# Masked attention, output projection and a routed expert feed-forward layer

A Trainium2 kernel in raw Bass, and a series of changes to it. Each change is traced through the code, then its result is given.

`build` runs three phases: `project_and_attend`, `route`, which projects the attention output, adds the input, normalises the sum and picks tokens for experts, and `experts`, which computes the expert layers and adds the residual. Each phase is a block of per-engine programs ordered against one another by semaphore counts. In `experts` the tensor engine runs `KD` = 4 passes of eight `gather` sets and one `layer_one`, while the scalar and vector engines empty the PSUM banks into `wide` and the vector engine accumulates `inner`. The sync queue refills `raw`, `f1` and the four `f2` pieces, the last three of which reuse `x0`, `raw[:, 0]` and `f1[:, 0]` once their readers are done. Then `make`, `keep`, `turn`, `combine` and `keep_sum` produce output tiles that gpsimd adds to `x2` and the sync queue stores.

## The inputs

The reference program's inputs, by name, type and shape:

~~~text
x: float32 [4, 1024, 512]
ctx_1024: float32 [4, 1024, 512]
L0_xattn_Wq: float32 [512, 512]
L0_xattn_Wk: float32 [512, 512]
L0_xattn_Wv: float32 [512, 512]
L0_xattn_bv: float32 [512]
L0_xattn_Wo: float32 [512, 512]
L0_xattn_bo: float32 [512]
L0_ffn_controller: float32 [512, 32, 4]
L0_ffn_f1: float32 [512, 32, 4, 32]
L0_ffn_bias: float32 [32, 4, 32]
L0_ffn_f2: float32 [32, 4, 32, 512]
~~~

## The kernel

This version passes the check below. Parts that the changes do not touch are left out, as marked.

~~~python
from contextlib import ExitStack
import concourse.bass as bass
from concourse import mybir
F32 = mybir.dt.float32
F32R = mybir.dt.float32r
BF16 = mybir.dt.bfloat16
ALU = mybir.AluOpType
ACT = mybir.ActivationFunctionType
AX = mybir.AxisListType
P = 128
B, S, D = 4, 1024, 512
H, HD = 16, 32
HG = 4
NG = H // HG
T = B * S
CH = 512
NCH = T // CH
KD = D // P
TT = CH // P
E, ES = 32, 4
NE = E * ES
F = 32
GT = E
NGR = T // GT
E4 = NE // 4
EPS = 1e-5
SCALE = float(HD) ** -0.5
MASKED = -1e30
SLOTS = 3
class Plan:
    pass
def scratch(nc):
    m = Plan()
    m.q_hi = nc.dram_tensor("q_hi", (NG, P, T), F32).ap()
    m.q_lo = nc.dram_tensor("q_lo", (NG, P, T), F32).ap()
    m.k_hi = nc.dram_tensor("k_hi", (NG, P, T), F32).ap()
    m.k_lo = nc.dram_tensor("k_lo", (NG, P, T), F32).ap()
    m.mean_rstd = nc.dram_tensor("mean_rstd_rows", (NCH, TT, 2, P), F32).ap()
    m.v = nc.dram_tensor("v_rows", (T, D), F32).ap()
    m.o = nc.dram_tensor("o_t", (NG, P, T), F32).ap()
    m.pick = nc.dram_tensor("pick_rows", (T // P, NE, P), F32).ap()
    m.x2 = nc.dram_tensor("x_mid", (T, D), F32).ap()
    m.xn = nc.dram_tensor("x_mid_norm", (T, D), F32).ap()
    return m
def held(eng, value):
    return value if isinstance(value, int) else eng.snap(value)
def project_and_attend(nc, a, m):
    NIT = B * NG
    ST = S // P
    R = 3 * HD
    NB = CH // 32
    LOADS = 10 * 16
    STEPS = [(0, 0), (0, 3), (0, 1), (0, 2)] + [(1, j) for j in (4, 0, 5, 1, 6, 2, 7, 3)]
    NS = len(STEPS)
    SPAN = [(max(CH * sh, P * j), CH * (sh + 1) - max(CH * sh, P * j)) for sh, j in STEPS]
    TOGETHER = [CH // w if w <= CH // 2 else 1 for _, w in SPAN]
    UNITS = [HG // n for n in TOGETHER]
    UNIT0 = [sum(UNITS[:k]) for k in range(NS + 1)]
    DIAG = [k for k, (sh, j) in enumerate(STEPS) if P * j >= CH * sh]
    CHUNKS = [(h, i, 0, (i + 1) * P, True) for h in range(HG) for i in range(ST // 2)]
    EARLY = len(CHUNKS)
# ... lines 62 to 65 left out
    NC = len(CHUNKS)
    TRIED = [sum(c[3] for c in CHUNKS[:n] if c[4]) for n in range(NC + 1)]
    GROUPS = [[k, k + 1] for k in range(0, NS, 2)]
    SLOTS_P = 4
    MASK0 = {k: sum(UNITS[i] for i in DIAG[:n]) for n, k in enumerate(DIAG)}
    MASKS = sum(UNITS[k] for k in DIAG)
    FULL = [k for k, (sh, j) in enumerate(STEPS) if P * j < CH * sh]
    JOINS = len(FULL) - 1
    FULL_AFTER = {6: 1, 8: 2, 10: 3}
    FETCH = 4
    INVERSIONS = {1: 1, 3: 0}
    TURN_SLOT = 2
# ... lines 78 to 82 left out
    def weight(n):
        return 0.23 + CHUNKS[n][3] / 960
# ... lines 85 to 95 left out
    PER, EARLY_AT = shares()
    TAKES = [PER] * (NIT - 1) + [[0] * len(GROUPS)]
# ... lines 98 to 102 left out
    SPOTS = [(c, at) for c in range(3, NCH - 1) for at in (0, 1, 4, 5, 6, 7, 8, 9, 10, 11)] + [(NCH - 1, at) for at in range(8)]
    assert len(SPOTS) == NC
    OURS = {spot: n for n, spot in enumerate(SPOTS)}
    TURN_AT = SPOTS[EARLY + 1]
    AHEAD = [(k, h) for k in GROUPS[0] for h in range(HG)]
    RINGS = {}
    with ExitStack() as ctx:
        def sb(name, shape, dt):
            return ctx.enter_context(nc.sbuf_tensor(name, shape, dt))
        def put(name, shape, dt, offset):
            return nc.alloc_sbuf_tensor_at(name, shape, dt, offset=offset)
        def sem(name):
            return ctx.enter_context(nc.semaphore(name))
# ... lines 116 to 153 left out
        TILE = KD * CH * 4
# ... lines 155 to 182 left out
        bank = ctx.enter_context(nc.psum_tensor("p2_bank", [P, 8, 512], F32))
        SR, MR = 3, 3
        SB, MX, OB, DB = 0, 3, 6, 7
        VB, FB, KB = 0, 2, 4
# ... lines 187 to 246 left out
        GPC = 12
        APC = 8
        CHAIN = 8
        HALVES = [slice(0, KD // 2), slice(KD // 2, KD)]
        ring = []
        first_ring = []
        def place(kind, n):
            RINGS[kind, n] = (MX + len(ring) % MR, ring[-MR] if len(ring) >= MR else None)
            ring.append((kind, n))
        def place_first(kind, n):
            RINGS[kind, n] = (FB + len(first_ring) % 2, first_ring[-2] if len(first_ring) >= 2 else None)
            first_ring.append((kind, n))
# ... lines 259 to 283 left out
        def fetch_v(eng, it):
            src = m.v.rearrange("(b t p) (g n) -> b g p t n", b=B, p=P, g=NG)[it // NG, it % NG]
            eng.dma_start(vt[it % SLOTS][:], src).then_inc(loaded[it % SLOTS], 16)
# ... lines 287 to 292 left out
        with nc.Block() as block:
# ... lines 294 to 312 left out
                def store(it, half):
                    sp.wait_ge(divided, it * 2 + half + 1)
                    sp.dma_start(m.o.rearrange("g p (b s) -> b g p s", b=B)[it // NG, it % NG][:, half * CH:(half + 1) * CH],
                                 o_n[:, half]).then_inc(o_stored[half], 16)
# ... lines 317 to 382 left out
            def _(pool):
                pool.wait_ge(w_lo_done, 2)
                pool.wait_ge(piece_lo, 2 * KD)
                pool.memset(ks[0][R:R + 1].bitcast(F32), 1.0).then_inc(row_ready, 1)
                pool.wait_ge(chain, (NCH - 1) * CHAIN + 1)
                pool.wait_ge(c_lo_done, NCH - 1)
                pool.memset(ks[1][R:R + 1].bitcast(F32), 1.0).then_inc(row_ready, 1)
                pool.wait_ge(filled, NCH * GPC)
                pool.memset(ks[2][R:R + 1].bitcast(F32), 1.0).then_inc(row_ready, 1)
                pool.wait_ge(row_ready, SLOTS)
                pool.wait_ge(const_in, 48)
                def mask(it, k):
                    e0, m = ident[:, 0:1], TOGETHER[k]
                    for u in range(UNITS[k]):
                        pool.wait_ge(exp_done, it * UNIT0[NS] + UNIT0[k] + u + 1)
                        if STEPS[k][1] == 0:
                            pool.tensor_tensor(pt[:, k % SLOTS_P, u, 0:1], e0, e0, ALU.mult)
                            part = pt[:, k % SLOTS_P, u, 1:P]
                            pool.affine_select(part, part, [[1, P - 1]], ALU.is_ge, 0.0, base=0,
                                               channel_multiplier=-1).then_inc(masked, 1)
                        else:
                            part = pt[:, k % SLOTS_P, u * m:(u + 1) * m, 0:P]
                            pool.affine_select(part, part, [[0, m], [1, P]], ALU.is_ge, 0.0, base=-1,
                                               channel_multiplier=-1).then_inc(masked, 1)
                def join(it, n):
                    if n == 1 and it > 0:
                        pool.wait_ge(step_done, it * NS)
                    for h in range(HG):
                        pool.wait_ge(exp_done, it * UNIT0[NS] + UNIT0[FULL[n]] + h + 1)
                        if n > 1:
                            pool.wait_ge(joined, (it * JOINS + n - 2) * HG + h + 1)
                        first = pt[:, FULL[0] % SLOTS_P, h] if n == 1 else p_sum[:, h]
                        pool.tensor_tensor(p_sum[:, h], first, pt[:, FULL[n] % SLOTS_P, h], ALU.add).then_inc(joined, 1)
                def divide(it, half):
                    pool.wait_ge(spread, it * 2 + half + 1)
                    pool.wait_ge(o_read, (it * 2 + half) * 2 + 2)
                    if it > 0:
                        pool.wait_ge(o_stored[half], it * 16)
                    pool.tensor_tensor(o_n[:, half], o_sb[:, half], r_sb[:, half], ALU.mult).then_inc(divided, 1)
                for it in range(NIT):
                    for k in DIAG:
                        mask(it, k)
                        if k in (4, 8):
                            half = 1 if k == 4 else 0
                            if it - half >= 0:
                                divide(it - half, half)
                        if k in FULL_AFTER:
                            join(it, FULL_AFTER[k])
                divide(NIT - 1, 1)
            @block.vector
            def _(dve):
                def link(c, n, ins):
                    ins.then_inc(chain, 1)
                    dve.wait_ge(chain, c * CHAIN + n)
# ... lines 437 to 469 left out
                def weight_lo(n, i):
                    dve.wait_ge(w_hi_done, n + 1)
                    dve.tensor_tensor(w_lo[i][:], w_raw[:, i], w_hi[:, i].bitcast(F32),
                                      ALU.subtract).then_inc(w_lo_done, 1)
# ... lines 474 to 484 left out
                def maximum(n):
# ... lines 486 to 491 left out
                    dve.wait_ge(mx_filled, n + 1)
                    to = mx_e if c < EARLY else mx_ab[:, int(t0 > 0)]
                    col = h * (ST // 2) + i % (ST // 2)
                    got = bank[:, RINGS["chunk", n][0], 0:w]
                    if diag:
                        scrap = tried[:, TRIED[c]:TRIED[c] + w]
                        if it == 0:
                            scrap = tried0[:, n % 4, 0:w]
                            if n >= 4:
                                dve.wait_ge(mx_read, n - 3)
                        dve.tensor_tensor_reduce(scrap, got, ban0[:] if i == 0 else ban[:, CH - w:CH],
                                                 1.0, -3e38, ALU.add, ALU.max, to[:, col:col + 1]).then_inc(mx_read, 1)
                    else:
                        dve.tensor_reduce(to[:, col:col + 1], got, AX.X, ALU.max).then_inc(mx_read, 1)
                    if c == NC - 1:
# ... lines 507 to 582 left out
            def _(act):
                def weight_hi(i):
                    act.wait_ge(w_in[i], 16)
                    act.copy(w_hi[:, i], w_raw[:, i]).then_inc(w_hi_done, 1)
                def chunk_sd(c):
                    act.wait_ge(chain, c * CHAIN + 3)
                    act.activation(sd[:], ve[:], ACT.Sqrt).then_inc(sd_ready, 1)
# ... lines 590 to 596 left out
                def take(it, half):
# ... lines 598 to 600 left out
                    act.copy(o_sb[:, half], bank[:, OB]).then_inc(o_read, 1)
                    act.wait_ge(step_done, it * NS + (4 if half == 0 else NS))
                    act.copy(d_sb[:, half], bank[:, DB]).then_inc(o_read, 1)
                def exponential(it, k, u):
# ... lines 605 to 670 left out
            def _(pe):
# ... lines 672 to 690 left out
                def turn(t):
                    it, late = t // 2, t % 2
                    if late:
                        pe.wait_ge(mx_ready, it + 1)
                    else:
                        pe.wait_ge(mx_read, it * NC + EARLY)
                    to = reuse("turn", t)
                    pe.transpose(bank[0:HG * ST // 2, to, 0:P], (mx_l if late else mx_e)[:], ident[:]).then_inc(mx_turned, 1)
                def score(it, k, h):
                    slot, (sh, j), m = it % SLOTS, STEPS[k], TOGETHER[k]
# ... lines 701 to 703 left out
                    if h == 0 and k in (0, 4):
                        pe.wait_ge(m_placed, 16 * (2 * it + (1 if k == 0 else 2)))
                    if n >= SR and h % m == 0:
                        pe.wait_ge(exp_done, n - SR + 1)
# ... lines 708 to 711 left out
                def values(it, k):
# ... lines 713 to 720 left out
                    for h in range(HG):
                        if k in DIAG:
                            pe.wait_ge(masked, it * MASKS + MASK0[k] + h // TOGETHER[k] + 1)
                        else:
                            pe.wait_ge(exp_done, it * UNIT0[NS] + UNIT0[k] + h + 1)
                        mm = pe.matmul(bank[h * HD:(h + 1) * HD, OB, c0:c0 + w], vt[it % SLOTS][:, j, h * HD:(h + 1) * HD],
# ... lines 727 to 732 left out
                def sums(it, k):
                    c0, w = SPAN[k][0] - CH * STEPS[k][0], SPAN[k][1]
                    for h in range(HG):
                        if k == FULL[-1]:
                            pe.wait_ge(joined, (it * JOINS + JOINS - 1) * HG + h + 1)
                        of = p_sum[:, h] if k == FULL[-1] else pt[:, k % SLOTS_P, h, 0:w]
                        mm = pe.matmul(bank[h * HD:(h + 1) * HD, DB, c0:c0 + w], ones[:], of,
                                       start=(k in (0, 4)), stop=(k in (3, NS - 1)),
                                       tile_position=(0, h * HD), skip_group_check=True)
                    mm.then_inc(step_done, 1)
                def full_width(it, g):
                    if g == EARLY_AT and it + 1 < NIT:
                        turn(2 * it + 2)
                    at, nxt = (it, GROUPS[g + 1]) if g + 1 < len(GROUPS) else (it + 1, GROUPS[0]) if it + 1 < NIT else (it, [])
                    ahead = [(k, h) for k in nxt for h in range(HG)]
                    n = BEFORE[it, g]
# ... lines 749 to 773 left out
                def body(c, first, last, spots):
                    if first:
# ... lines 776 to 779 left out
                        pe.wait_ge(w_lo_done, 1)
                    else:
                        pe.wait_ge(c_lo_done, c)
                        for g in range(NG):
# ... lines 784 to 828 left out
def route(nc, a, m, keep):
    NT = T // P
    GQ = P // GT
    CHAIN = 7
    XR = 3
    MID, END = 2, 3
    with ExitStack() as ctx:
        def sb(name, shape, dt):
            return ctx.enter_context(nc.sbuf_tensor(name, shape, dt))
        def sem(name):
            return ctx.enter_context(nc.semaphore(name))
        wo_raw = sb("wo_raw", [P, KD, D], F32)
        wo_hi = sb("wo_hi", [P, KD, D], F32R)
        wo_lo = sb("wo_lo", [P, KD, D], F32R)
        ctl = sb("ctl", [P, KD, NE], F32)
        bo_row = sb("bo_row", [P, D], F32)
        ident = sb("ident3", [P, P], F32)
# ... lines 846 to 863 left out
        bank = ctx.enter_context(nc.psum_tensor("p3_bank", [P, 8, 512], F32))
        A, TB, LB, DB = 0, 2, 4, 6
# ... lines 866 to 889 left out
        f1_early = sem("f1_early")
        f1_src = a.f1.rearrange("(k p) (e f) -> k p (e f)", p=P, f=F)
        o_src = m.o.rearrange("g p (i s) -> i p g s", s=P)
        x_src = a.x.rearrange("b s d -> (b s) d").rearrange("(i p) d -> i p d", p=P)
        x2_dst = m.x2.rearrange("(i p) d -> i p d", p=P)
        xn_dst = m.xn.rearrange("(i p) d -> i p d", p=P)
        with nc.Block() as block:
            @block.sync
            def _(sp):
                sp.dma_start(wo_raw[:], a.wo_t.rearrange("(k p) n -> p k n", p=P)).then_inc(const_in, 16)
                def load_o(i):
                    if i >= XR:
                        sp.wait_ge(o_lo_done, i - XR + 1)
                    sp.dma_start(o_raw[:, i % XR], o_src[i]).then_inc(o_loaded[i % XR], 16)
                def load_x(i):
                    if i >= XR:
                        sp.wait_ge(x2_done, i - XR + 1)
                    sp.dma_start(xb[:, i % XR], x_src[i]).then_inc(x_loaded[i % XR], 16)
                def second_quarter(h):
                    n = NT // 2
                    for u in range(XR):
                        sp.wait_ge(xn_stored[u], 16 * len(range(u, (h + 1) * n, XR)))
                    if h == 1:
                        sp.wait_ge(keep.raw_in, 16)
                    sp.dma_start(keep.raw[:, 1, h * n * P:(h + 1) * n * P].rearrange("p (i d) -> p i d", d=P),
                                 m.xn.rearrange("(i p) (k d) -> k p i d", p=P, d=P)[1, :, h * n:(h + 1) * n]).then_inc(keep.raw_in, 16)
                load_o(0)
                load_x(0)
                for dst, src in ((bo_row[:], a.bo.unsqueeze(0).broadcast_to([P, D])),
                                 (ident[:], a.ident), (ctl[:], a.controller.rearrange("(k p) n -> p k n", p=P)),
                                 (tie[:], a.tie_row.unsqueeze(0).broadcast_to([P, GT]))):
                    sp.dma_start(dst, src).then_inc(const_in, 16)
                for i in range(1, XR):
                    load_o(i)
                    load_x(i)
                for s in range(NT + END):
                    if s + XR < NT:
                        load_o(s + XR)
                    if 0 < s <= NT:
                        sp.wait_ge(x2_done, s)
                        sp.dma_start(x2_dst[s - 1], x2[:, (s - 1) % XR]).then_inc(x2_stored[(s - 1) % XR], 16)
                        if s - 1 + XR < NT:
                            load_x(s - 1 + XR)
                    if s >= END:
                        sp.wait_ge(pick_t_done, s - END + 1)
                        sp.dma_start(m.pick[s - END], pick_t[:, (s - END) % XR]).then_inc(pick_stored[(s - END) % XR], 16)
                    if 0 < s <= NT:
                        sp.wait_ge(xn_done, s)
                        sp.dma_start(xn_dst[s - 1], xn[:, (s - 1) % XR]).then_inc(xn_stored[(s - 1) % XR], 16)
                    if s == 1:
                        sp.dma_start(keep.f1[:, 0], f1_src[0]).then_inc(f1_early, 16)
                        sp.dma_start(keep.f1[:, 1], f1_src[1]).then_inc(f1_early, 16)
                        sp.dma_start(keep.bias[:], a.bias_col).then_inc(f1_early, 16)
                    if s == NT * 3 // 4:
                        second_quarter(0)
                second_quarter(1)
                sp.wait_ge(f1_early, 48)
                for u in range(XR):
                    n = len(range(u, NT, XR))
                    sp.wait_ge(x2_stored[u], 16 * n)
                    sp.wait_ge(xn_stored[u], 16 * n)
                    sp.wait_ge(pick_stored[u], 16 * n)
            @block.gpsimd
            def _(pool):
                pool.wait_ge(const_in, 16 * 5)
                for i in range(NT):
                    pool.wait_ge(o_hi_done, i + 1)
                    if i >= XR:
                        pool.wait_ge(attended, i - XR + 1)
                    pool.tensor_tensor(o_lo[:, i % XR], o_raw[:, i % XR], o_hi[:, i % XR].bitcast(F32),
                                       ALU.subtract).then_inc(o_lo_done, 1)
                    pool.wait_ge(x_loaded[i % XR], (i // XR) * 16 + 16)
                    pool.tensor_tensor(xb[:, i % XR], xb[:, i % XR], bo_row[:], ALU.add).then_inc(xb_done, 1)
            @block.scalar
            def _(act):
                act.wait_ge(const_in, 16 * 5)
                act.copy(wo_hi[:], wo_raw[:]).then_inc(wo_split, 1)
                def o_part(i):
                    act.wait_ge(o_loaded[i % XR], (i // XR) * 16 + 16)
                    if i >= XR:
                        act.wait_ge(attended, i - XR + 1)
                    act.copy(o_hi[:, i % XR], o_raw[:, i % XR]).then_inc(o_hi_done, 1)
                o_part(0)
                o_part(1)
                for s in range(NT + END):
                    mid, end = s - MID, s - END
                    if 0 < s <= NT:
                        act.wait_ge(chain, (s - 1) * CHAIN + 3)
                        act.activation(sd[:], ve[:], ACT.Sqrt).then_inc(sd_done, 1)
                    if 0 <= mid < NT:
                        act.wait_ge(turned, mid + 1)
                        if mid >= 2:
                            act.wait_ge(routed, mid - 1)
                        act.copy(xn_t[:, mid % 2], bank[:, TB + mid % 2]).then_inc(xn_t_done, 1)
                    if 0 < s <= NT:
                        act.wait_ge(xn_done, s)
                        act.copy(keep.x0[:, s - 1], xn[:, (s - 1) % XR, 0:P]).then_inc(x0_done, 1)
                    if s + 2 < NT:
                        o_part(s + 2)
                    if 0 <= end:
                        act.wait_ge(pick_turned, end + 1)
                        act.copy(keep.pick_tok[:, end], bank[:, DB + end % 2, 0:NE]).then_inc(pick_kept, 1)
            @block.vector
            def _(dve):
# ... lines 994 to 996 left out
                def link(i, n, ins):
                    ins.then_inc(chain, 1)
                    dve.wait_ge(chain, i * CHAIN + n)
# ... lines 1000 to 1028 left out
                def spread(i):
                    dve.wait_ge(x2_done, i + 1)
                    dve.bn_stats(stats[:], x2[:, i % XR]).then_inc(chain, 1)
                def moments(i):
                    dve.wait_ge(chain, i * CHAIN + 1)
                    dve.bn_aggr(mv[:], stats[:]).then_inc(chain, 1)
# ... lines 1035 to 1038 left out
                def apply(i):
# ... lines 1040 to 1047 left out
                    dve.tensor_scalar(xn[:, i % XR], x2[:, i % XR], mv[:, 0:1], rstd[:], ALU.subtract,
                                      ALU.mult).then_inc(xn_done, 1)
                for s in range(NT + MID):
                    old = s - MID
                    if s < NT:
                        add_input(s)
                        spread(s)
                    if old >= 0:
                        add_tie(old)
                    if s < NT:
                        moments(s)
                    if old >= 0:
                        find_best(old)
                    if s < NT:
                        variance(s)
                    if old >= 0:
                        choose(old)
                    if s < NT:
                        apply(s)
            @block.tensor
            def _(pe):
                pe.wait_ge(wo_split, 2)
                def project_out(i, ks):
                    for k in ks:
                        oh, ol = o_hi[:, i % XR, k], o_lo[:, i % XR, k]
                        pe.matmul(bank[:, A + i % 2], oh, wo_hi[:, k], start=(k == 0), stop=False)
                        pe.matmul(bank[:, A + i % 2], oh, wo_lo[:, k], start=False, stop=False)
                        mm = pe.matmul(bank[:, A + i % 2], ol, wo_hi[:, k], start=False, stop=(k == KD - 1))
                    return mm
                for s in range(NT + END):
                    mid, end = s - MID, s - END
                    if s < NT:
                        pe.wait_ge(o_lo_done, s + 1)
                        if s >= 2:
                            pe.wait_ge(x2_done, s - 1)
                        project_out(s, range(0, KD // 2))
                    if 0 <= mid < NT:
                        pe.wait_ge(xn_done, mid + 1)
                        if mid >= 2:
                            pe.wait_ge(xn_t_done, mid - 1)
                        for k in range(KD):
                            mm = pe.transpose(bank[:, TB + mid % 2, k * P:(k + 1) * P], xn[:, mid % XR, k * P:(k + 1) * P],
                                              ident[:])
                        mm.then_inc(turned, 1)
                    if s < NT:
                        project_out(s, range(KD // 2, KD)).then_inc(attended, 1)
                    if 0 <= end:
                        pe.wait_ge(pick_t_done, end + 1)
                        if end >= 2:
                            pe.wait_ge(pick_kept, end - 1)
                        pe.transpose(bank[:, DB + end % 2, 0:P], pick_t[:, end % XR], ident[:]).then_inc(pick_turned, 1)
                    if 0 <= mid < NT:
                        pe.wait_ge(xn_t_done, mid + 1)
                        if mid >= 2:
                            pe.wait_ge(pick_t_done, mid - 1)
                        for k in range(KD):
                            mm = pe.matmul(bank[:, LB + mid % 2, 0:P], ctl[:, k], xn_t[:, mid % 2, k],
                                           start=(k == 0), stop=(k == KD - 1))
                        mm.then_inc(routed, 1)
def experts(nc, a, m, kept):
    NT = T // P
    GQ = P // GT
    TS = 4
    SETS = NT // TS
    EQ = 4
    NQ = E4 // EQ
    UT = 4
    XR, SR = 3, 4
    HALVES = 2
    DH = D // HALVES
    UNITS = B * HALVES
    CHUNKS = DH // P
    HALF = T // 2
    IDX = NE // 4
    MQ = IDX // 4
    PAIRS = MQ
    RING = 3
    ONCE = 32
    SUM = 2 * RING
    SUMS = [(h * CHUNKS + ch, b * 2 + w) for b in range(B) for h in range(HALVES) for ch in range(CHUNKS) for w in range(2)]
    with ExitStack() as ctx:
        def sb(name, shape, dt):
            return ctx.enter_context(nc.sbuf_tensor(name, shape, dt))
        def sem(name):
            return ctx.enter_context(nc.semaphore(name))
        inner, pick_tok, x0, f1, bias = kept.inner, kept.pick_tok, kept.x0, kept.f1, kept.bias
        raw, raw_in = kept.raw, kept.raw_in
        wide = sb("wide", [P, NE * NGR], F32)
        x2 = sb("x2_in", [P, XR, UT, P], F32)
        o_sum = sb("o_sum", [P, SR, UT, P], F32)
        bank = ctx.enter_context(nc.psum_tensor("p4_bank", [P, 8, 512], F32))
        disp = wide[:].rearrange("p (e g) -> p e g", e=NE)
        y = [wide[:, i * IDX * DH:(i + 1) * IDX * DH].rearrange("p (d i) -> p d i", i=IDX) for i in range(2)]
        y_rows = [nc.alloc_sbuf_tensor_at(f"y_rows{i}", [P, GT // 2, P, 2], F32, offset=at)
                  for i, at in enumerate((kept.raw_at + T * 4, kept.f1_at + NE * F * 4))]
        pick = nc.alloc_sbuf_tensor_at("pick_exp", [P, T // P, NE], F32, offset=kept.pick_at)
        f2 = [t.rearrange("p (e d) -> p e d", d=D)
              for t in (kept.spare[:], x0[:].rearrange("p i d -> p (i d)"), raw[:, 0], f1[:, 0])]
        PIECE = E4 // len(f2)
        f1_in = sem("f1_in")
        gathered = sem("gathered")
        taken_a = sem("taken_a")
        taken_v = sem("taken_v")
        hidden = sem("hidden")
        inner_done = sem("inner_done")
        f2_in = [sem(f"f2_in{i}") for i in range(len(f2))]
        pick_in = sem("pick_in")
        x_in = [sem(f"x4_in{i}") for i in range(XR)]
        stored = [sem(f"out_stored{i}") for i in range(SR)]
        active = sem("inner_active")
        made = sem("y_made")
        kept_y = sem("y_kept")
        turned = sem("y_turned")
        summed = sem("summed")
        sum_kept = sem("sum_kept")
        added = sem("added")
        xn_src = m.xn.rearrange("(i p) (k d) -> k p i d", p=P, d=P)
        f1_src = a.f1.rearrange("(k p) (e f) -> k p (e f)", p=P, f=F)
        x2_src = m.x2.rearrange("(u n p) (c d) -> c u p n d", n=UT, p=P, d=P)
        o_dst = a.out.rearrange("b s d -> (b s) d").rearrange("(u n p) (c d) -> c u p n d", n=UT, p=P, d=P)
        p_src = m.pick.rearrange("i e t -> e i t")
        f2_src = a.f2.rearrange("p (i e) d -> i p e d", e=PIECE)
        with nc.Block() as block:
            @block.sync
            def _(sp):
                def load_rows(k):
                    sp.wait_ge(gathered, (k - 1) * SETS)
                    for h in range(2):
                        tiles = slice(h * NT // 2, (h + 1) * NT // 2)
                        sp.dma_start(raw[:, k % 2, h * HALF:(h + 1) * HALF].rearrange("p (i d) -> p i d", d=P),
                                     xn_src[k, :, tiles]).then_inc(raw_in, 16)
                        sp.wait_ge(raw_in, (k - 1) * 32 + h * 16 + 16)
                def load_f1(k):
                    sp.wait_ge(hidden, (k - 1) * NQ)
                    sp.dma_start(f1[:, k % 2], f1_src[k]).then_inc(f1_in, 16)
                    sp.wait_ge(f1_in, (k - 2) * 16 + 16)
                def load_f2(i):
                    if i == 1:
                        sp.wait_ge(gathered, SETS)
                    elif i == 2:
                        sp.wait_ge(gathered, 3 * SETS)
                    elif i == 3:
                        sp.wait_ge(hidden, (KD - 1) * NQ)
                    sp.dma_start(f2[i], f2_src[i]).then_inc(f2_in[i], 16)
                def load_x(v):
                    if v >= XR:
                        sp.wait_ge(added, v - XR + 1)
                    sp.dma_start(x2[:, v % XR], x2_src[SUMS[v][0], SUMS[v][1]]).then_inc(x_in[v % XR], 16)
                def store(v):
                    sp.wait_ge(added, v + 1)
                    sp.dma_start(o_dst[SUMS[v][0], SUMS[v][1]], o_sum[:, v % SR]).then_inc(stored[v % SR], 16)
                sp.wait_ge(raw_in, 32)
                load_rows(2)
                for v in range(XR):
                    load_x(v)
                load_f2(0)
                load_f1(2)
                load_f2(1)
                load_rows(3)
                load_f1(3)
                load_f2(2)
                load_f2(3)
                sp.wait_ge(gathered, KD * SETS)
                for h in range(4):
                    sp.dma_start(pick[:, h * (NT // 4):(h + 1) * (NT // 4)],
                                 p_src[:, h * (NT // 4):(h + 1) * (NT // 4)]).then_inc(pick_in, 16)
                for v in range(len(SUMS)):
                    store(v)
                    if v + XR < len(SUMS):
                        load_x(v + XR)
                for i in range(SR):
                    sp.wait_ge(stored[i], 16 * (len(SUMS) // SR))
            @block.gpsimd
            def _(pool):
                for v in range(len(SUMS)):
                    pool.wait_ge(x_in[v % XR], 16 * (v // XR + 1))
                    pool.wait_ge(sum_kept, v + 1)
                    pool.tensor_tensor(o_sum[:, v % SR], o_sum[:, v % SR], x2[:, v % XR], ALU.add).then_inc(added, 1)
            def gathered_rows(n, half):
                groups = slice(half * GQ // 2, (half + 1) * GQ // 2)
                return (disp[:, :, n * TS * GQ:(n + 1) * TS * GQ].rearrange("p e (t g) -> p e t g", g=GQ)[:, :, :, groups],
                        bank[:, n % 2 * GQ:(n % 2 + 1) * GQ].rearrange("p g (t e) -> p e t g", t=TS)[:, :, :, groups])
            @block.scalar
            def _(act):
                def activate(n):
                    act.wait_ge(inner_done, (KD - 1) * NQ + n + 1)
                    part = inner[:, n * EQ:(n + 1) * EQ]
                    act.activation(part, part, ACT.Relu).then_inc(active, 1)
                def keep(u, pair):
                    n, mp, qp = u * PAIRS + pair, pair // 2, pair % 2
                    act.wait_ge(made, n + 1)
                    if pair == 0 and u >= 2:
                        act.wait_ge(turned, (u - 1) * CHUNKS)
                    to = y[u % 2][:, :, pair * 4:pair * 4 + 4].rearrange("p d (m q) -> p d m q", q=2)
                    act.copy(to, bank[:, n % RING * 2:n % RING * 2 + 2].rearrange("p q (m d) -> p d m q", m=2)).then_inc(kept_y, 1)
                def keep_sum(v):
                    act.wait_ge(summed, v + 1)
                    if v >= SR:
                        act.wait_ge(stored[v % SR], 16 * (v // SR))
                    act.copy(o_sum[:, v % SR].rearrange("p n d -> p (n d)"), bank[:, SUM + v % 2]).then_inc(sum_kept, 1)
                for k in range(KD):
                    for n in range(SETS):
                        act.wait_ge(gathered, k * SETS + n + 1)
                        if k > 0 and n == 0:
                            act.wait_ge(hidden, k * NQ)
                        act.copy(*gathered_rows(n, 0)).then_inc(taken_a, 1)
                for n in range(NQ):
                    activate(n)
                for pair in range(PAIRS):
                    keep(0, pair)
                for u in range(UNITS):
                    for pair in range(PAIRS):
                        if u + 1 < UNITS:
                            keep(u + 1, pair)
                        if pair < 2 and u > 0:
                            keep_sum(u * 2 * CHUNKS - 2 + pair)
                        elif 4 <= pair < 6:
                            keep_sum(u * 2 * CHUNKS + pair - 4)
                for w in range(2):
                    keep_sum(len(SUMS) - 2 + w)
            @block.vector
            def _(dve):
                def add_up(k, n):
                    part = inner[:, n * EQ:(n + 1) * EQ]
                    got = bank[:, n].rearrange("p (e g) -> p e g", e=EQ)
                    dve.wait_ge(hidden, k * NQ + n + 1)
                    if k == 0:
                        dve.tensor_tensor(part, got, bias[:, n * EQ:(n + 1) * EQ].unsqueeze(2).broadcast_to([P, EQ, NGR]),
                                          ALU.add).then_inc(inner_done, 1)
                    else:
                        dve.wait_ge(inner_done, (k - 1) * NQ + n + 1)
                        dve.tensor_tensor(part, got, part, ALU.add).then_inc(inner_done, 1)
                def turn(u, ch):
                    dve.wait_ge(kept_y, (u + 1) * PAIRS)
                    if u > 0:
                        dve.wait_ge(summed, ((u - 1) * CHUNKS + ch) * 2 + 2)
                    for d in range(0, P, ONCE):
                        ins = dve.transpose(y_rows[ch][:, :, d:d + ONCE].rearrange("p a d b -> p d a b"),
                                            y[u % 2][:, ch * P + d:ch * P + d + ONCE])
                    ins.then_inc(turned, 1)
                for k in range(KD):
                    for n in range(SETS):
                        dve.wait_ge(gathered, k * SETS + n + 1)
                        if k > 0 and n == 0:
                            dve.wait_ge(hidden, k * NQ)
                        dve.tensor_copy(*gathered_rows(n, 1)).then_inc(taken_v, 1)
                    for n in range(NQ):
                        add_up(k, n)
                for u in range(UNITS):
                    for ch in range(CHUNKS):
                        turn(u, ch)
            @block.tensor
            def _(pe):
                def gather(k, n):
                    if k > 0:
                        pe.wait_ge(raw_in, (k - 1) * 32 + n // (SETS // 2) * 16 + 16)
                    if n >= 2:
                        pe.wait_ge(taken_a, k * SETS + n - 1)
                        pe.wait_ge(taken_v, k * SETS + n - 1)
                    elif k > 0:
                        pe.wait_ge(inner_done, (k - 1) * NQ + (n + 1) * GQ)
                    for t in range(TS):
                        i = n * TS + t
                        rows = x0[:, i] if k == 0 else raw[:, k % 2, i * P:(i + 1) * P]
                        for g in range(GQ):
                            part = slice(g * GT, (g + 1) * GT)
                            mm = pe.matmul(bank[:, n % 2 * GQ + g, t * NE:(t + 1) * NE], rows[part], pick_tok[part, i],
                                           start=True, stop=True, tile_position=(g * GT, 0))
                    mm.then_inc(gathered, 1)
                def layer_one(k):
                    if k > 1:
                        pe.wait_ge(f1_in, (k - 1) * 16)
                    pe.wait_ge(taken_a, (k + 1) * SETS)
                    pe.wait_ge(taken_v, (k + 1) * SETS)
                    for n in range(NQ):
                        for e in range(EQ):
                            for q in range(4):
                                es = e * IDX + n // 2 * 8 + q // 2 * 4 + n % 2 * 2 + q % 2
                                mm = pe.matmul(bank[q * F:(q + 1) * F, n, e * NGR:(e + 1) * NGR],
                                               f1[:, k % 2, es * F:(es + 1) * F], disp[:, es], start=True, stop=True,
                                               tile_position=(0, q * F), skip_group_check=True)
                        mm.then_inc(hidden, 1)
                def make(u, pair):
                    b, h, mp, qp = u // HALVES, u % HALVES, pair // 2, pair % 2
                    n = u * PAIRS + pair
                    if u == 0:
                        pe.wait_ge(f2_in[mp], 16)
                        pe.wait_ge(active, mp * 2 + 2)
                    if n >= RING:
                        pe.wait_ge(kept_y, n - RING + 1)
                    else:
                        pe.wait_ge(inner_done, (KD - 1) * NQ + n * 2 + 2)
                    for i in range(2):
                        for q in range(qp * 2, qp * 2 + 2):
                            part = slice(q * F, (q + 1) * F)
                            for c in range(4):
                                e = (mp * 2 + i) * 4 + c
                                mm = pe.matmul(bank[c * GT:(c + 1) * GT, n % RING * 2 + q % 2, i * DH:(i + 1) * DH],
                                               inner[part, e, b * GT:(b + 1) * GT], f2[e // PIECE][part, e % PIECE, h * DH:(h + 1) * DH],
                                               start=True, stop=True, tile_position=(q * F, c * GT), skip_group_check=True)
                    mm.then_inc(made, 1)
                def combine(u, ch):
                    for w in range(2):
                        v = (u * CHUNKS + ch) * 2 + w
                        if v == 0:
                            pe.wait_ge(pick_in, 16 * 4)
                            pe.wait_ge(inner_done, KD * NQ)
                        if w == 0:
                            pe.wait_ge(turned, u * CHUNKS + ch + 1)
                        if v >= 2:
                            pe.wait_ge(sum_kept, v - 1)
                        for n in range(UT):
                            i = SUMS[v][1] * UT + n
                            for g in range(GQ):
# ... lines 1362 to 1365 left out
                for k in range(KD):
                    for n in range(SETS):
                        gather(k, n)
                    layer_one(k)
# ... lines 1370 to 1380 left out
def build(nc, a, m):
    project_and_attend(nc, a, m)
    with ExitStack() as ctx:
        def sb(name, shape, dt):
            return ctx.enter_context(nc.sbuf_tensor(name, shape, dt))
        keep = Plan()
        keep.inner = sb("inner", [P, E4, NGR], F32)
        keep.pick_at = nc.sbuf_base
        keep.pick_tok = sb("pick_tok", [P, T // P, NE], F32)
        keep.x0 = sb("x0", [P, T // P, P], F32)
        keep.spare = sb("f2_first", [P, T], F32)
        keep.f1_at = nc.sbuf_base
        keep.f1 = sb("f1_sb", [P, 2, NE * F], F32)
        keep.bias = sb("bias_sb", [P, E4], F32)
        keep.raw_at = nc.sbuf_base
        keep.raw = sb("raw", [P, 2, T], F32)
        keep.raw_in = ctx.enter_context(nc.semaphore("xn_raw_in"))
        route(nc, a, m, keep)
        experts(nc, a, m, keep)
def layout(**inputs):
    import numpy as np
    def arr(x):
        return np.ascontiguousarray(np.asarray(x))
# ... lines 1404 to 1409 left out
    out = {
# ... lines 1411 to 1418 left out
        "bo": arr(i["L0_xattn_bo"]),
        "controller": arr(i["L0_ffn_controller"]).reshape(D, NE),
        "f1": arr(i["L0_ffn_f1"]).reshape(D, NE * F),
        "bias_col": arr(arr(i["L0_ffn_bias"]).reshape(4, 4, 2, 2, 2, F).transpose(2, 4, 5, 1, 3, 0)).reshape(P, E4),
        "f2": arr(arr(i["L0_ffn_f2"]).reshape(4, 4, 2, 2, 2, F, D).transpose(2, 4, 5, 1, 3, 0, 6)).reshape(P, E4, D),
        "ident": np.eye(P, dtype=np.float32),
        "mask_st": arr(np.stack([ban.T, ban0.T])),
# ... lines 1426 to 1428 left out
def kernel(**inputs):
# ... lines 1430 to 1434 left out
    for name, x in layout(**inputs).items():
        arrays["in_" + name] = x
        a.__dict__[name] = nc.dram_tensor("in_" + name, x.shape, mybir.dt.from_np(x.dtype), kind="ExternalInput").ap()
    a.out = nc.dram_tensor("out", (B, S, D), F32, kind="ExternalOutput").ap()
# ... lines 1439 to 1442 left out
~~~

## The check

Each version is built for the chip and then run in the instruction-level simulator with its race detector on. The run must end, and the outputs must be finite and agree with the reference within bounds. A version can fail by a data race (a PSUM bank conflict among them), a semaphore race, a deadlock, NaN or inf, wrong values, a read of memory that it has not written, or a refusal by the build. The simulator fills memory that was never written with NaN and refuses most reads of bytes that still belong to an earlier tile.

## Change 1, to the kernel above

~~~diff
--- before.py
+++ after.py
@@ -1331,7 +1331,7 @@
                     b, h, mp, qp = u // HALVES, u % HALVES, pair // 2, pair % 2
                     n = u * PAIRS + pair
                     if u == 0:
-                        pe.wait_ge(f2_in[mp], 16)
+                        pe.wait_ge(f2_in[mp], 32)
                         pe.wait_ge(active, mp * 2 + 2)
                     if n >= RING:
                         pe.wait_ge(kept_y, n - RING + 1)
~~~

The change raises the count that `make` waits for on `f2_in[mp]`, when `u == 0`, from 16 to 32. Two things are to be checked: whether the transfers `load_f2` issues on each `f2_in[i]` add up to 32, and whether all of `f2[mp]` that the matmuls of `make` read has landed once that wait passes.

`load_f2(i)` issues one transfer, `sp.dma_start(f2[i], f2_src[i]).then_inc(f2_in[i], 16)`, and the sync block calls it once for each `i` from 0 to 3. Each `f2_in[i]` therefore ends at 16. `make(0, pair)` asks for 32 on `f2_in[mp]`, twice what its piece receives.

In `make`, `e = (mp * 2 + i) * 4 + c` runs from `mp * 8` to `mp * 8 + 7`, and `PIECE` is 8, so `f2[e // PIECE]` is exactly `f2[mp]`. The single transfer fills that whole piece, and the Trainium skill, in "DMA: Bandwidth & Descriptors", states that the full 16 means all the data has landed. The data is complete at 16, yet the wait never passes.

The tensor engine is held at `f2_in[0]` in `make(0, 0)`, so `made` stays 0 and `keep(0, 0)` on the scalar engine waits for 1. `turn(0, 0)` waits for `kept_y` at 8. `keep_sum` lies behind `keep` on the scalar queue, so gpsimd waits for `sum_kept` at 1 and `store(0)` for `added` at 1. The result is a deadlock.

Verdict: it deadlocks.

Result: the version deadlocked.

~~~text
DeadlockException: Deadlock detected!
simulate(): machine quiescent with 26 timeline(s) still parked — deadlock:
  core 0 I-15670: parked on SemWait { wait: SyncWait { sync_type: semaphore, id: 219, ant_name: Some("added"), wait_mode: sem_ge_imm, wait_value: Some(1), wait_reg: None }, receive_overhead_ns: 0 }
  core 0 I-15799: parked on SemWait { wait: SyncWait { sync_type: semaphore, id: 218, ant_name: Some("sum_kept"), wait_mode: sem_ge_imm, wait_value: Some(1), wait_reg: None }, receive_overhead_ns: 35 }
  core 0 I-15801: parked on DeviceAcquire { device: Engine { engine: Pool, component: WAIT_STAGE }, role: OTHER, parts: DeviceParts { mask: 65535, mode: 0 } }
[cut]
~~~

## Change 2, to the kernel above

~~~diff
--- before.py
+++ after.py
@@ -1117,7 +1117,8 @@
     DH = D // HALVES
     UNITS = B * HALVES
     CHUNKS = DH // P
-    HALF = T // 2
+    QT = T // 4
+    RAWS = (0, 0, 32, 96, 160)
     IDX = NE // 4
     MQ = IDX // 4
     PAIRS = MQ
@@ -1172,15 +1173,17 @@
             def _(sp):
                 def load_rows(k):
                     sp.wait_ge(gathered, (k - 1) * SETS)
-                    for h in range(2):
-                        tiles = slice(h * NT // 2, (h + 1) * NT // 2)
-                        sp.dma_start(raw[:, k % 2, h * HALF:(h + 1) * HALF].rearrange("p (i d) -> p i d", d=P),
+                    for h in range(4):
+                        tiles = slice(h * NT // 4, (h + 1) * NT // 4)
+                        sp.dma_start(raw[:, k % 2, h * QT:(h + 1) * QT].rearrange("p (i d) -> p i d", d=P),
                                      xn_src[k, :, tiles]).then_inc(raw_in, 16)
-                        sp.wait_ge(raw_in, (k - 1) * 32 + h * 16 + 16)
+                        sp.wait_ge(raw_in, RAWS[k] + (h + 1) * 16)
                 def load_f1(k):
                     sp.wait_ge(hidden, (k - 1) * NQ)
-                    sp.dma_start(f1[:, k % 2], f1_src[k]).then_inc(f1_in, 16)
-                    sp.wait_ge(f1_in, (k - 2) * 16 + 16)
+                    for h in range(2):
+                        part = slice(h * NE * F // 2, (h + 1) * NE * F // 2)
+                        sp.dma_start(f1[:, k % 2, part], f1_src[k, :, part]).then_inc(f1_in, 16)
+                        sp.wait_ge(f1_in, (k - 2) * 32 + h * 16 + 16)
                 def load_f2(i):
                     if i == 1:
                         sp.wait_ge(gathered, SETS)
@@ -1188,7 +1191,10 @@
                         sp.wait_ge(gathered, 3 * SETS)
                     elif i == 3:
                         sp.wait_ge(hidden, (KD - 1) * NQ)
-                    sp.dma_start(f2[i], f2_src[i]).then_inc(f2_in[i], 16)
+                    for h in range(2):
+                        part = slice(h * PIECE // 2, (h + 1) * PIECE // 2)
+                        sp.dma_start(f2[i][:, part], f2_src[i][:, part]).then_inc(f2_in[i], 16)
+                        sp.wait_ge(f2_in[i], h * 16 + 16)
                 def load_x(v):
                     if v >= XR:
                         sp.wait_ge(added, v - XR + 1)
@@ -1300,7 +1306,7 @@
             def _(pe):
                 def gather(k, n):
                     if k > 0:
-                        pe.wait_ge(raw_in, (k - 1) * 32 + n // (SETS // 2) * 16 + 16)
+                        pe.wait_ge(raw_in, RAWS[k] + (n // (SETS // 2) * 16 + 16 if k == 1 else n // (SETS // 4) * 16 + 16))
                     if n >= 2:
                         pe.wait_ge(taken_a, k * SETS + n - 1)
                         pe.wait_ge(taken_v, k * SETS + n - 1)
@@ -1316,7 +1322,7 @@
                     mm.then_inc(gathered, 1)
                 def layer_one(k):
                     if k > 1:
-                        pe.wait_ge(f1_in, (k - 1) * 16)
+                        pe.wait_ge(f1_in, (k - 1) * 32)
                     pe.wait_ge(taken_a, (k + 1) * SETS)
                     pe.wait_ge(taken_v, (k + 1) * SETS)
                     for n in range(NQ):
@@ -1331,7 +1337,7 @@
                     b, h, mp, qp = u // HALVES, u % HALVES, pair // 2, pair % 2
                     n = u * PAIRS + pair
                     if u == 0:
-                        pe.wait_ge(f2_in[mp], 16)
+                        pe.wait_ge(f2_in[mp], 32)
                         pe.wait_ge(active, mp * 2 + 2)
                     if n >= RING:
                         pe.wait_ge(kept_y, n - RING + 1)
~~~

The change splits the transfers of `load_rows` into quarters and those of `load_f1` and `load_f2` into halves, and rewrites the matching waits. Two things are to be checked: whether the `RAWS` thresholds in `gather` cover the part of `raw` each set reads, and whether the counts on `f1_in` and `f2_in` in `layer_one` and `make` equal what the split transfers add by then.

`second_quarter` in `route` adds 16 to `raw_in` for tiles 0 to 15 and 16 for tiles 16 to 31, so `gather(1, n)` waits for 16 at sets 0 to 3 and 32 at sets 4 to 7. Each later quarter is `QT` = 1024 elements, eight tiles or two sets. `load_rows(2)` steps the count through 48, 64, 80 and 96, and `load_rows(3)` through 112, 128, 144 and 160. `gather` asks for `RAWS[k] + n // 2 * 16 + 16`, with `RAWS` 32 and 96, the quarter holding set `n`. The sync queue awaits each quarter before the next, so a count names one quarter.

`load_f1(2)` takes `f1_in` to 32 and `load_f1(3)` to 64, the values `(k - 1) * 32` in `layer_one`. Each `f2_in[i]` gets 16 + 16, the 32 of `make`, covering entries 0 to 7.

The queue's outside waits are still met: `load_f1(3)` needs `hidden` at 16, from passes 0 and 1, and `load_f2(3)` needs 24, from `layer_one(2)`, whose `f1_in` of 32 was supplied earlier. Its waits on `gathered` ask for passes whose rows were loaded in `route` or earlier on the queue. Every read is covered and every count is reached.

Verdict: it passes the check.

Result: the version passed the check.

## Change 3, to the kernel above

~~~diff
--- before.py
+++ after.py
@@ -1316,7 +1316,7 @@
                     mm.then_inc(gathered, 1)
                 def layer_one(k):
                     if k > 1:
-                        pe.wait_ge(f1_in, (k - 1) * 16)
+                        pe.wait_ge(f1_in, (k - 1) * 64)
                     pe.wait_ge(taken_a, (k + 1) * SETS)
                     pe.wait_ge(taken_v, (k + 1) * SETS)
                     for n in range(NQ):
~~~

The change raises the `f1_in` threshold in `layer_one`, for `k > 1`, from `(k - 1) * 16` to `(k - 1) * 64`. Two things are to be checked: whether `f1[:, k % 2]` holds the rows of pass `k` when the matmuls of `layer_one` read it, and whether the increments by `load_f1` on `f1_in` can reach the new threshold while `layer_one(k)` waits.

`load_f1(2)` waits for `hidden` at 8, so `layer_one(0)` has finished with `f1[:, 0]`, and one transfer then fills the whole slot with `f1_src[2]`. `load_f1(3)` writes `f1[:, 1]`. The next writer of slot 0 is `load_f2(3)`, since `f2[3]` is built on `f1[:, 0]`, and it waits for `hidden` at 24, which includes `layer_one(2)`. The rows of pass 2 are therefore in place and stay there.

Each `load_f1` adds 16 to `f1_in`. `load_f1(3)` needs `hidden` at 16, which passes 0 and 1 supply, so it is issued too and the count stands at 32. `layer_one(2)` asks for 1 * 64 = 64, and the sync block has no third `load_f1`.

The tensor engine stops there with `hidden` at 16 and `gathered` at 24. The sync queue passes `load_f2(2)` at 24 and stops in `load_f2(3)`, which needs `hidden` at 24. `add_up(2, 0)` needs `hidden` at 17, and the scalar engine needs `gathered` at 25 for pass 3. Gpsimd waits for `sum_kept`. All of them depend on the stopped engine: a deadlock.

Verdict: it deadlocks.

Result: the version deadlocked.

~~~text
DeadlockException: Deadlock detected!
simulate(): machine quiescent with 6 timeline(s) still parked — deadlock:
  The program has branches, so an instruction said to be still to come may never run.
  Core 0: PE is stuck at I-17159 (EventSemaphore, just before kernel.py:1326): f1_in (Sem195) is 32 and must be >= 64. Everything found on this core that adds to it has run; SP I-15658 (DMACopy, kernel.py:1182) is the last in program order.
  Core 0: PL is stuck at I-15799 (TensorTensor, kernel.py:1225): sum_kept (Sem218) is 0 and must be >= 1. ACT I-16005 (TensorCopy, kernel.py:1247) would add 1, but comes 30 instructions after I-15946, where ACT is stuck; 31 more instructions would add to it.
[cut]
~~~
